# A change to a kernel

A Trainium2 kernel in raw Bass. Each change is traced through the code before it is run; then its result is given, and at the end why.

## The inputs

From the reference program:

~~~python
kernel_name = 'mk_gnn_preln_d4_gnn_r16_d4c8c2'
~~~

The reference program's inputs, by name, type and shape:

~~~text
x: float32 [6250, 128]
src: int32 [100000]
dst: int32 [100000]
L0_gnn_W: float32 [128, 128]
L0_gnn_attn_l: float32 [2, 64]
L0_gnn_attn_r: float32 [2, 64]
L0_gnn_bias: float32 [128]
L0_gnn_gamma: float32 [128]
L0_gnn_beta: float32 [128]
L1_gnn_W1: float32 [128, 256]
L1_gnn_att_src1: float32 [4, 64]
L1_gnn_att_dst1: float32 [4, 64]
L1_gnn_bias1: float32 [256]
L1_gnn_W2: float32 [256, 128]
L1_gnn_att_src2: float32 [1, 128]
L1_gnn_att_dst2: float32 [1, 128]
L1_gnn_bias2: float32 [128]
L2_gnn_W1l: float32 [128, 128]
L2_gnn_b1l: float32 [128]
L2_gnn_W1r: float32 [128, 128]
L2_gnn_W2l: float32 [128, 128]
L2_gnn_b2l: float32 [128]
L2_gnn_W2r: float32 [128, 128]
L3_gnn_Wq_w: float32 [128, 256]
L3_gnn_Wq_b: float32 [256]
L3_gnn_Wk_w: float32 [128, 256]
L3_gnn_Wk_b: float32 [256]
L3_gnn_Wo_w: float32 [1280, 128]
L3_gnn_Wo_b: float32 [128]
~~~

## The kernel

This version passes the check below. Parts that the changes do not touch are left out, as marked.

~~~python
import numpy as np
import concourse.bass as bass
from concourse import mybir
F32 = mybir.dt.float32
BF16 = mybir.dt.bfloat16
I32 = mybir.dt.int32
U32 = mybir.dt.uint32
I16 = mybir.dt.int16
ALU = mybir.AluOpType
ACT = mybir.ActivationFunctionType
AX = mybir.AxisListType.X
ds = bass.ds
P = 128
N = 6250
E = 100000
D = 128
NBLK = -(-N // P)
NPAD = NBLK * P
TAIL_NODES = N - (NBLK - 1) * P
ROWT = 7
ROWE = ROWT * P
# ... lines 22 to 28 stand in the diff
HALF = RING // 2
CHUNK = 16
NCHUNK = NT // CHUNK
GCOLS = 392
NEG = -1.0e38
# ... lines 34 to 40 stand in the diff
        self.sem = nc.alloc_semaphore(name)
        self.past = 0
    def ended(self, n):
        self.past += n
class Carve:
    def __init__(self, ap):
        self.ap = ap
        self.at = 0
    def take(self, shape, dt=F32):
        n = int(np.prod(shape))
        words = n if dt in (F32, I32, U32) else -(-n // 2)
        words += words % 2
        v = self.ap[:, self.at:self.at + words]
        self.at += words
        assert self.at <= self.ap.shape[1], (self.at, self.ap.shape)
        if dt != F32:
            v = v.bitcast(dt)
        v = v[:, 0:n]
        if len(shape) == 2:
            v = v.rearrange("p (a b) -> p a b", b=shape[1])
        elif len(shape) == 3:
            v = v.rearrange("p (a b c) -> p a b c", b=shape[1], c=shape[2])
        return v
class Mem:
    pass
def allocate(nc):
    m = Mem()
    def sb(name, free, dt=F32):
        return nc.alloc_sbuf_tensor(name, [P, free], dt)[:, :]
# ... lines 70 to 72 left out
    m.dst_f = sb("dst_f", NT)
# ... lines 74 to 78 left out
    m.ident_b = sb("ident_b", P, BF16)
    m.ones = sb("ones", P)
    m.zero = sb("zero", 512, BF16)
    m.mask = sb("mask", NBLK)
# ... lines 83 to 89 stand in the diff
    m.seg_start = sb("seg_start", ROWE)
    m.seg_inside = sb("seg_inside", ROWE)
    m.head_keep = sb("head_keep", ROWE)
# ... lines 93 to 100 stand in the diff
    m.agg = nc.alloc_psum_tensor("agg", [P, 2, 512], F32)[:, :, :]
    m.pa = nc.alloc_psum_tensor("pa", [P, 512], F32)[:, :]
    m.pb = nc.alloc_psum_tensor("pb", [P, 512], F32)[:, :]
    m.kv = nc.alloc_psum_tensor("kv", [P, 512], F32)[:, :]
    m.vs = nc.alloc_psum_tensor("vs", [P, 512], F32)[:, :]
    m.gathered = [Signal(nc, f"gathered{i}") for i in range(RING)]
    m.rows_ready = Signal(nc, "rows_ready")
    m.rows_free = Signal(nc, "rows_free")
    m.onehot_ready = Signal(nc, "onehot_ready")
    m.onehot_free = Signal(nc, "onehot_free")
    m.agg_done = Signal(nc, "agg_done")
    m.agg_free = Signal(nc, "agg_free")
    m.vec_to_pe = Signal(nc, "vec_to_pe")
# ... lines 114 to 116 left out
    m.stored = Signal(nc, "stored")
    m.loaded = Signal(nc, "loaded")
    m.idx_copied = Signal(nc, "idx_copied")
    m.vec_to_store = Signal(nc, "vec_to_store")
# ... lines 121 to 131 left out
    m.qk_loaded = Signal(nc, "qk_loaded")
    m.qk_used = Signal(nc, "qk_used")
    m.moved = Signal(nc, "moved")
    m.sums_read = Signal(nc, "sums_read")
# ... lines 136 to 143 stand in the diff
def flat(ap):
    return ap.rearrange("p a b -> p (a b)")
def split3(v, src, hi, mid, lo, rest):
    v.tensor_copy(hi, src)
    v.drain()
    v.tensor_tensor(rest, src, hi, ALU.subtract)
    v.drain()
    v.tensor_copy(mid, rest)
    v.drain()
    v.tensor_tensor(lo, rest, mid, ALU.subtract)
    v.drain()
def setup(nc, m, src, dst):
# ... lines 156 to 177 left out
    off = c2.take([64])
    ptr = c2.take([NBLK])
    zero_f = c2.take([1024])
    R = ROWS
    def rows(line, a, n, lead=0):
# ... lines 183 to 185 left out
    with nc.Block() as block:
        @block.sync
        def _(sp):
# ... lines 189 to 199 left out
            for H in (2, 4, 1):
                flat_line = m.inj_line[H].rearrange("(a b) c -> a (b c)", a=112)
                width = flat_line.shape[1]
# ... lines 203 to 227 left out
        def _(v):
# ... lines 229 to 254 left out
            for n, (what, to) in enumerate(((src_f, m.src_idx), (hi_f, m.src_hi), (dst_r, m.dst_f))):
                for k in range(ROWT):
                    ps = (m.pa, m.pb)[(n * ROWT + k) % 2]
# ... lines 258 to 286 left out
            v.drain().then_inc(m.vec_to_pe.sem, 1)
            v.wait_ge(m.agg_done.sem, 2)
            v.tensor_copy(tot, m.pb[:, 64:64 + NBLK])
            v.memset(off, 0.0)
            v.drain()
# ... lines 292 to 302 stand in the diff
            v.drain()
            v.tensor_tensor(tot, tot, ptr, ALU.add)
# ... lines 305 to 310 left out
        def _(pe):
            pe.wait_ge(m.pool_to_vec.sem, 1)
            for n, what in enumerate((src_f, hi_f, dst_r)):
                for k in range(ROWT):
                    ps = (m.pa, m.pb)[(n * ROWT + k) % 2]
# ... lines 316 to 323 left out
            with pe.Fori(0, NT // 16) as j:
                for half in range(2):
                    pe.wait_ge(m.onehot_ready.sem, 2 * j + half + 1)
                    for i in range(half * 8, half * 8 + 8):
                        last = pe.matmul(m.pa[:, 0:NBLK], lo_hot[:, i, :], hi_hot[:, i, :], start=False, stop=True,
                                         skip_group_check=True)
                    last.then_inc(m.onehot_free.sem, 1)
            pe.matmul(m.pa[:, 0:1], m.zero[:, 0:P], m.zero[:, 0:1], start=False, stop=True,
                      skip_group_check=True).then_inc(m.agg_done.sem, 1)
# ... lines 333 to 345 left out
class NodeSteps:
    def __init__(self, b, sig, per_block):
        self.b, self.sig, self.per, self.n = b, sig, per_block, 0
    def give(self, ins):
        ins.then_inc(self.sig.sem, 1)
        self.n += 1
    def wait(self, eng):
        self.n += 1
        eng.wait_ge(self.sig.sem, self.sig.past + self.b * self.per + self.n)
def vec_layer_norm(v, x, out, stat, to_act, from_act, extra=None):
    v.bn_stats(stat[:, 0:6], x)
    v.drain()
    v.bn_aggr(stat[:, 6:8], stat[:, 0:6])
    v.drain()
    v.tensor_scalar(stat[:, 8:9], stat[:, 7:8], EPS, None, ALU.add)
    to_act.give(v.drain())
    from_act.wait(v)
    v.reciprocal(stat[:, 10:11], stat[:, 9:10])
    v.drain()
    v.tensor_scalar(out, x, stat[:, 6:7], stat[:, 10:11], ALU.subtract, ALU.mult)
    v.drain()
def act_layer_norm(a, stat, to_vec, from_vec):
    from_vec.wait(a)
    to_vec.give(a.activation(stat[:, 9:10], stat[:, 8:9], ACT.Sqrt))
class Layout:
# ... lines 371 to 389 stand in the diff
            self.ks = c.take([257])
# ... lines 391 to 397 left out
            self.wk = c.take([256])
# ... lines 399 to 421 stand in the diff
    elif i == 1:
        W.take([264]); w2x = W.take([2, 130]); bias = W.take([256])
    elif i == 2:
# ... lines 425 to 437 stand in the diff
            sp.sem_inc(m.rows_ready.sem, RING)
            with sp.Fori(0, NT // RING) as j:
                for s in range(RING):
                    sp.wait_ge(m.gathered[s].sem, m.gathered[s].past + j * 16 + 16)
                    sp.sem_inc(m.rows_ready.sem, 1)
# ... lines 443 to 458 left out
        def _(v):
            if layer3:
# ... lines 461 to 463 left out
                v.tensor_copy(L.vss[0:1, :, 0:128], m.vs[0:1, 0:256].rearrange("p (a b) -> p a b", b=128))
# ... lines 465 to 556 stand in the diff
                    to_pe.give(v.drain())
# ... lines 558 to 603 stand in the diff
                        to_pe.give(v.drain())
                        from_pe.wait(v)
# ... lines 606 to 618 left out
                        for h in range(2):
                            v.tensor_scalar(L.qn[:, h * D:(h + 1) * D], L.qk[:, h * D:(h + 1) * D], L.rd[:, h:h + 1],
                                            None, ALU.mult)
                            v.tensor_scalar(L.ks[:, h * D:(h + 1) * D], L.qk[:, 256 + h * D:256 + (h + 1) * D],
                                            L.rd[:, 2 + h:3 + h], None, ALU.mult)
                        v.tensor_copy(L.ks[:, 256:257], m.mask[:, ds(b, 1)])
# ... lines 625 to 665 stand in the diff
                to_vec = NodeSteps(b, m.act_to_vec, n_va)
                from_vec = NodeSteps(b, m.vec_to_act, n_va)
                if with_self:
                    s.wait_ge(m.self_used.sem, m.self_used.past + b + 1)
                    s.dma_start(L.self_rows[:, 0:width], m.table[i][ds(b * P, P), :]).then_inc(m.self_loaded.sem, 16)
                if layer3:
                    s.wait_ge(m.qk_used.sem, m.qk_used.past + b + 1)
                    s.dma_start(flat(L.qt), m.q_line[ds(b * P, P), :]).then_inc(m.qk_loaded.sem, 16)
                    s.dma_start(L.ks, m.k_line[ds(b * P, P), :]).then_inc(m.qk_loaded.sem, 16)
                for _n in range({0: 2, 2: 1, 4: 1}.get(i, 0)):
                    act_layer_norm(s, L.stat, to_vec, from_vec)
                if i == 4:
                    from_vec.wait(s)
# ... lines 679 to 686 stand in the diff
                if i == 4:
                    s.dma_start(m.q_line[ds(b * P, P), :], flat(L.qt)).then_inc(m.qk_used.sem, 16)
                    s.dma_start(m.k_line[ds(b * P, P), :], L.ks).then_inc(m.qk_used.sem, 16)
            if i == 4:
                s.wait_ge(m.qk_used.sem, m.qk_used.past + NBLK * 32 + 1)
            if i == 8:
                s.dma_start(out[0:(NBLK - 1) * P, :].rearrange("(b p) d -> p b d", p=P)[TAIL_NODES:P],
                            m.x[TAIL_NODES:P, 0:NBLK - 1, :]).then_inc(m.stored.sem, 16)
                s.wait_ge(m.stored.sem, m.stored.past + NBLK * 16 + 16)
            else:
                s.wait_ge(m.stored.sem, m.stored.past + NBLK * 16)
        @block.tensor
# ... lines 699 to 705 stand in the diff
                pe.sem_inc(m.qk_used.sem, 1)
            if layer3:
                pe.wait_ge(m.sums_read.sem, m.sums_read.past + 1)
# ... lines 709 to 755 stand in the diff
                    from_vec.wait(pe)
                    to_vec.give(pe.matmul(m.pb[:, 0:264], L.ht[:, 0, :], w_x, start=True, stop=True))
                elif i == 1:
                    from_vec.wait(pe)
# ... lines 760 to 764 left out
                elif i in (3, 4):
# ... lines 766 to 771 left out
                    if i == 4:
                        from_vec.wait(pe)
                        to_vec.give(pe.transpose(m.pa[:, 0:P], L.hs, m.ident))
                        from_vec.wait(pe)
                        pe.matmul(m.pb[:, 0:256], L.ht[:, 0, :], L.wq, start=True, stop=True)
                        pe.matmul(m.pb[:, 256:512], L.ht[:, 0, :], L.wk, start=True, stop=True)
# ... lines 778 to 792 stand in the diff
                                         start=False, stop=True)
                    to_vec.give(last)
                    from_vec.wait(pe)
# ... lines 796 to 821 stand in the diff
    m.act_to_vec.ended(NBLK * n_va)
    m.vec_to_store.ended(NBLK)
# ... lines 824 to 830 stand in the diff
        m.qk_loaded.ended(32 * NBLK)
# ... lines 832 to 834 left out
def edge_weights(nc, m, i):
    H = (2, 4, 1)[i]
    with_self = i > 0
    c = Carve(m.shared)
    el = c.take([NT, H])
# ... lines 840 to 845 left out
    tab = c.take([3 * H, NBLK], BF16)
    tab_rest = c.take([H, NBLK])
    c.at = tail_at
# ... lines 849 to 853 left out
    last = c.take([8])
# ... lines 855 to 858 left out
    node_t = c.take([NBLK, H])
# ... lines 860 to 871 stand in the diff
    max_line, inj_line = m.max_line[H], m.inj_line[H]
    G = NBLK // 7
    with nc.Block() as block:
# ... lines 875 to 924 left out
        def _(v):
# ... lines 926 to 958 left out
            to_pe = [2 + n]
            from_pe = [n]
# ... lines 961 to 1011 left out
            v.drain().then_inc(m.vec_to_pool.sem, 1)
# ... lines 1013 to 1026 stand in the diff
            v.drain()
# ... lines 1028 to 1039 left out
            v.wait_ge(m.act_to_vec.sem, m.act_to_vec.past + (2 if with_self else 1))
            give_pe()
# ... lines 1042 to 1057 stand in the diff
            n = 0
            if with_self:
                s.wait_ge(m.vec_to_act.sem, m.vec_to_act.past + 1)
                s.activation(node_t, node_t, ACT.Exp).then_inc(m.act_to_vec.sem, 1)
# ... lines 1062 to 1065 left out
        def _(pe):
# ... lines 1067 to 1070 left out
            with pe.Fori(0, NCHUNK) as q:
                pe.wait_ge(m.lo_onehot.sem, m.lo_onehot.past + q + 1)
                for u in range(units):
                    ps = (m.pa, m.pb)[u % 2]
# ... lines 1075 to 1123 left out
def line(ap):
# ... lines 1125 to 1131 stand in the diff
    sd = c.take([NBLK])
    rstd = c.take([NBLK])
    w_x = c.take([132])
    att = c.take([2, D])
# ... lines 1136 to 1142 stand in the diff
        def _(sp):
            load = m.loaded.sem
            sp.wait_ge(m.vec_to_store.sem, m.vec_to_store.past + 1)
# ... lines 1146 to 1152 left out
            sp.wait_ge(m.vec_to_store.sem, m.vec_to_store.past + 2)
            sp.dma_start(m.table[0].rearrange("(b p) w -> p b w", p=P), tab).then_inc(m.stored.sem, 16)
            sp.wait_ge(m.stored.sem, m.stored.past + 16)
        @block.vector
        def _(v):
# ... lines 1158 to 1166 stand in the diff
            v.tensor_reduce(w_x[:, D:D + 4], prod.rearrange("p j (h c) -> p (j h) c", c=64), AX, ALU.add)
# ... lines 1168 to 1184 left out
            v.drain().then_inc(m.vec_to_act.sem, 1)
# ... lines 1186 to 1195 stand in the diff
        def _(s):
# ... lines 1197 to 1224 left out
def prepare(nc, m, i, a):
    L = Layout(m, i)
    W = L.wt
    tmp = Carve(m.shared)
    tmp.at = NBLK * D
# ... lines 1230 to 1317 left out
~~~

## The check

Each version is built for the chip and then run in the instruction-level simulator with its race detector on. The run must end, and the outputs must be finite and agree with the reference within bounds. A version can fail by a data race, a semaphore race, a deadlock, NaN or inf, wrong values, a read of memory that it has not written, or a refusal by the build. The simulator fills memory that was never written with NaN and refuses most reads of bytes that still belong to an earlier tile.

## Change 1, to the kernel above

~~~diff
--- before.py
+++ after.py
@@ -22,7 +22,7 @@
 ROWS = -(-E // ROWE)
 NT = ROWS * ROWT
 EPAD = NT * P
-LAST_TILE = E // P
+LAST_GROUP = E // (2 * P)
 FULL_ROWS = E // ROWE
 TAIL = E - FULL_ROWS * ROWE
 RING = 16
@@ -34,7 +34,6 @@
 EPS = 1e-5
 SLOPE = 0.2
 BIG_INDEX = 1 << 20
-OH_MATS = 48
 assert NT % RING == 0 and NT % CHUNK == 0 and E % P == 32 and GCOLS == 8 * NBLK
 class Signal:
     def __init__(self, nc, name):
@@ -83,7 +82,7 @@
     m.deg = sb("deg", NBLK)
     m.deg_inv = sb("deg_inv", NBLK)
     m.has = sb("has", NBLK)
-    m.first_tile = sb("first_tile", 64, I32)
+    m.first_group = sb("first_group", 64, I32)
     m.idx_stage = sb("idx_stage", RING, U32)
     m.start_idx = sb("start_idx", NBLK, U32)
     m.last_idx = sb("last_idx", NBLK, U32)
@@ -93,8 +92,8 @@
     m.row_neg = sb("row_neg", P)
     m.row_inside = sb("row_inside", P)
     m.alpha = sb("alpha", NBLK * 8)
-    m.w_self = sb("w_self", NBLK * 12)
-    m.edge_w = sb("edge_w", NT * 12)
+    m.w_self = sb("w_self", NBLK * 4)
+    m.edge_w = sb("edge_w", 4800)
     m.weights = sb("weights", 3200)
     m.post = sb("post", 2340)
     m.shared = sb("shared", 15600)
@@ -136,8 +135,8 @@
     m.lo_line = nc.dram_tensor("lo_line", [1, EPAD], BF16).ap()
     m.max_line = {H: nc.dram_tensor(f"max_line{H}_{k}", [EPAD, H], F32).ap() for k, H in enumerate((2, 4, 1))}
     m.inj_line = {H: nc.dram_tensor(f"inj_line{H}_{k}", [EPAD, 2 * H], F32).ap() for k, H in enumerate((2, 4, 1))}
-    widths = [390, 780, 387, 384, 384, 384, 768, 768, 768]
-    m.table = [nc.dram_tensor(f"table{i}", [NPAD, w], BF16).ap() for i, w in enumerate(widths)]
+    widths = [130, 260, 129, 128, 128, 128, 256, 256, 256]
+    m.table = [nc.dram_tensor(f"table{i}", [NPAD, w], F32).ap() for i, w in enumerate(widths)]
     m.q_line = nc.dram_tensor("q_line", [NBLK * P, 256], F32).ap()
     m.k_line = nc.dram_tensor("k_line", [NBLK * P, 257], F32).ap()
     return m
@@ -292,11 +291,11 @@
             v.tensor_tensor_scan(off[:, 1:NBLK + 1], m.ones[:, 0:NBLK], tot, 0.0, ALU.mult, ALU.add)
             v.drain()
             v.tensor_tensor(ptr, m.pb[:, 0:NBLK], off[:, 0:NBLK], ALU.add)
-            v.tensor_copy(m.first_tile, off)
+            v.tensor_copy(m.first_group, off)
             v.tensor_scalar(m.has, m.deg, 0.0, None, ALU.is_gt)
             v.tensor_scalar(m.deg_inv, m.deg, 1.0, None, ALU.max)
             v.drain()
-            v.tensor_scalar(m.first_tile, m.first_tile, 7, None, ALU.logical_shift_right)
+            v.tensor_scalar(m.first_group, m.first_group, 8, None, ALU.logical_shift_right)
             v.reciprocal(m.deg_inv, m.deg_inv)
             v.tensor_scalar(tot, m.has, -float(BIG_INDEX), float(BIG_INDEX), ALU.mult, ALU.add)
             v.tensor_tensor(off[:, 0:NBLK], ptr, m.deg, ALU.add)
@@ -371,19 +370,19 @@
     def __init__(self, m, i):
         c = Carve(m.shared)
         self.acc = c.take([NBLK, D])
-        self.rows_base = c.take([RING * 780], BF16)
-        self.oh = c.take([OH_MATS * P], BF16)
+        self.rows_base = c.take([RING * 260])
+        self.oh = c.take([2, P])
+        self.msg = c.take([2, 260])
         c = Carve(m.post)
         self.stat = c.take([16])
-        self.nd = c.take({0: [2, 65], 1: [4, 65]}.get(i, [1, 129]))
+        self.own = c.take([4, 65] if i == 1 else [1, 129])
         self.rd = c.take([4])
         self.o = c.take([256])
         self.hs = c.take([D])
-        self.rest = c.take([264])
         self.t = c.take([2, 129])
         self.ht = c.take([2, P])
-        self.tb = c.take([780], BF16)
-        self.self_rows = c.take([780], BF16)
+        self.tb = c.take([260])
+        self.self_rows = c.take([260])
         self.wt = Carve(m.weights)
         c = Carve(m.edge_w)
         if i >= 4:
@@ -399,23 +398,24 @@
             self.bqk = c.take([512])
             self.wo = c.take([10, D])
             self.bo = c.take([D])
-PARTS = [(0, 195), (0, 130), (0, 65)]
+def key_sums(pe, m, L):
+    for h in range(2):
+        pe.matmul(m.kv[:, h * 129:(h + 1) * 129], L.ks[:, h * D:(h + 1) * D], L.t[:, h, :],
+                  start=False, stop=True, skip_group_check=True)
+        pe.matmul(m.vs[0:1, h * D:(h + 1) * D], L.ks[:, 256:257], L.t[:, h, 0:D],
+                  start=False, stop=True, skip_group_check=True)
 def edge_pass(nc, m, i, a, out):
     heads = (2, 4, 1, 0, 0, 0, 0, 0, 0)[i]
     width = m.table[i].shape[1]
-    mats = max(1, 3 * heads)
-    slots = {1: 16, 3: 16, 6: 8, 12: 4}[mats]
+    cols = 129 if i == 2 else 65
+    weigh_rows = i in (0, 1)
     with_self = i in (1, 2)
+    layer3 = i >= 5
     L = Layout(m, i)
     rows = L.rows_base[:, 0:RING * width]
-    oh = L.oh
-    halves = [(0, 390), (1, 390)] if i == 1 else [(0, width)] if width <= 390 else [(0, 384), (1, 384)]
-    layer3 = i >= 5
-    c65 = 129 if i == 2 else 65
     n_va = (2, 0, 1, 0, 2, 0, 0, 0, 0)[i]
-    n_vp = {0: 2, 1: 2, 2: 0, 3: 2, 4: 5, 5: 2, 6: 2, 7: 2, 8: 2}[i]
+    n_vp = {0: 2, 1: 2, 2: 0, 3: 2, 4: 5, 5: 3, 6: 3, 7: 3, 8: 3}[i]
     n_pv = {0: 2, 1: 2, 2: 0, 3: 2, 4: 5, 5: 3, 6: 3, 7: 3, 8: 3}[i]
-    stores_out = i == 8
     W = L.wt
     if i == 0:
         w_x = W.take([264]); bias = W.take([D]); gamma = W.take([D]); beta = W.take([D])
@@ -425,13 +425,11 @@
         bias = W.take([D])
     elif i in (3, 4):
         w_l = W.take([D]); w_r = W.take([D]); bias = W.take([D])
-    if with_self:
-        W.take([1024 - W.at]) if W.at < 1024 else None
-        self_oh = W.take([12 * P], BF16)
-    def mat(slot_it, j):
-        return oh[:, ds((slot_it % slots) * (mats * P) + j * P, P)]
-    def row(slot, a0, n):
-        return rows[:, ds(slot * width + a0, n)]
+    def groups(eng, b):
+        return (eng.value_load(m.first_group[0:1, ds(b, 1)], min_val=0, max_val=LAST_GROUP),
+                eng.value_load(m.first_group[0:1, ds(b + 1, 1)], min_val=0, max_val=LAST_GROUP))
+    def row(t):
+        return rows[:, ds((t % RING) * width, width)]
     with nc.Block() as block:
         @block.sync
         def _(sp):
@@ -465,92 +463,96 @@
                 v.drain().then_inc(m.sums_read.sem, 1)
             if i in (0, 1):
                 nh, nc_ = ((4, 65), (1, 129))[i]
-                tbv = L.tb[:, 0:nh * 3 * nc_].rearrange("p (h k c) -> p h k c", k=3, c=nc_)
-                v.memset(tbv[:, :, :, nc_ - 1:nc_], 0.0)
-                v.drain()
-                v.memset(tbv[:, :, 0, nc_ - 1:nc_], 1.0)
+                tbv = L.tb[:, 0:nh * nc_].rearrange("p (h c) -> p h c", c=nc_)
+                v.memset(tbv[:, :, nc_ - 1:nc_], 1.0)
             if i in (4, 5, 6, 7):
                 v.memset(L.t[:, :, 128:129], 1.0)
             v.drain()
-            with v.Fori(0, NBLK) as b:
-                f0 = v.value_load(m.first_tile[0:1, ds(b, 1)], min_val=0, max_val=LAST_TILE)
-                f1 = v.value_load(m.first_tile[0:1, ds(b + 1, 1)], min_val=0, max_val=LAST_TILE)
+            def hot(b, g, s):
+                t = 2 * g + s
                 node = m.iota_n[:, ds(b * P, P)]
+                v.wait_ge(m.onehot_free.sem, m.onehot_free.past + 2 * (g + b) + s + 1)
+                if weigh_rows:
+                    v.tensor_scalar(L.oh[:, s, :], node, m.dst_f[:, ds(t, 1)], None, ALU.is_equal)
+                    v.wait_ge(m.rows_ready.sem, m.rows_ready.past + RING + t + 1)
+                    v.tensor_tensor(L.msg[:, s, 0:width].rearrange("p (h c) -> p h c", c=cols),
+                                    row(t).rearrange("p (h c) -> p h c", c=cols),
+                                    m.edge_w[:, ds(t * heads, heads)].unsqueeze(2).to_broadcast([P, heads, cols]),
+                                    ALU.mult).then_inc(m.onehot_ready.sem, 1)
+                elif heads:
+                    v.tensor_scalar(L.oh[:, s, :], node, m.dst_f[:, ds(t, 1)], m.edge_w[:, ds(t, 1)],
+                                    ALU.is_equal, ALU.mult).then_inc(m.onehot_ready.sem, 1)
+                else:
+                    v.tensor_scalar(L.oh[:, s, :], node, m.dst_f[:, ds(t, 1)], None,
+                                    ALU.is_equal).then_inc(m.onehot_ready.sem, 1)
+            def one_hots(b):
+                g0, g1 = groups(v, b)
+                with v.If(g1 > g0):
+                    with v.Fori(g0, g1) as g:
+                        hot(b, g, 0)
+                        hot(b, g, 1)
+                v.nop()
+                hot(b, g1, 0)
+                hot(b, g1, 1)
+            def node_part(b):
                 to_act = NodeSteps(b, m.vec_to_act, n_va)
                 from_act = NodeSteps(b, m.act_to_vec, n_va)
                 to_pe = NodeSteps(b, m.vec_to_pe, n_vp)
                 from_pe = NodeSteps(b, m.pe_to_vec, n_pv)
+                xb = flat(m.x[:, ds(b, 1), :])
+                hb = flat(m.h[:, ds(b, 1), :])
+                accb = flat(L.acc[:, ds(b, 1), :])
+                agg = flat(m.agg[:, ds(b % 2, 1), 0:width])
+                o = L.o[:, 0:D]
+                def next_norm(to):
+                    vec_layer_norm(v, xb, to, L.stat, to_act, from_act)
+                    v.tensor_scalar(to, to, 0.0, None, ALU.max)
+                    v.drain()
+                def staged_free():
+                    v.wait_ge(m.stored.sem, m.stored.past + b * 16)
                 if with_self:
-                    v.wait_ge(m.self_used.sem, m.self_used.past + b + 1)
-                    for j in range(mats):
-                        v.tensor_scalar(self_oh[:, j * P:(j + 1) * P], m.ident_b,
-                                        m.w_self[:, ds(b * mats + j, 1)], None, ALU.mult)
-                    v.drain().then_inc(m.self_ready.sem, 1)
-                def hot(t):
-                    v.wait_ge(m.onehot_free.sem, m.onehot_free.past + t + b + 1)
-                    for j in range(mats):
-                        last = v.tensor_scalar(mat(t + b, j), node, m.dst_f[:, ds(t, 1)],
-                                               m.edge_w[:, ds(t * mats + j, 1)] if heads else None,
-                                               ALU.is_equal, *([ALU.mult] if heads else []))
-                    last.then_inc(m.onehot_ready.sem, 1)
-                with v.If(f1 > f0):
-                    with v.Fori(f0, f1) as t:
-                        hot(t)
-                v.nop()
-                hot(f1)
+                    v.wait_ge(m.self_loaded.sem, m.self_loaded.past + b * 16 + 16)
+                    v.tensor_tensor(L.own, L.self_rows[:, 0:width].rearrange("p (h c) -> p h c", c=cols),
+                                    m.w_self[:, ds(b * heads, heads)].unsqueeze(2).to_broadcast([P, heads, cols]),
+                                    ALU.mult)
+                    v.drain().then_inc(m.self_used.sem, 1)
                 v.wait_ge(m.agg_done.sem, m.agg_done.past + b + 1)
                 if heads:
-                    hb = min(heads, 2)
-                    for bank, n in halves:
-                        v.tensor_reduce(L.nd[:, bank * 2:bank * 2 + hb, :],
-                                        m.agg[:, bank, 0:n].rearrange("p (h k c) -> p h c k", k=3, c=c65), AX, ALU.add)
-                else:
-                    for bank, n in halves:
-                        v.tensor_reduce(L.o[:, bank * D:bank * D + D],
-                                        m.agg[:, bank, 0:n].rearrange("p (k c) -> p c k", k=3), AX, ALU.add)
-                v.drain().then_inc(m.agg_free.sem, 1)
-                if heads:
-                    w = c65 - 1
-                    v.tensor_scalar(L.rd[:, 0:heads], L.nd[:, :, w], 0.5, None, ALU.max)
+                    w = cols - 1
+                    sums = agg.rearrange("p (h c) -> p h c", c=cols)
+                    if with_self:
+                        v.tensor_tensor(L.own, sums, L.own, ALU.add)
+                        v.drain().then_inc(m.agg_free.sem, 1)
+                        sums = L.own
+                    v.tensor_scalar(L.rd[:, 0:heads], sums[:, :, w], 0.5, None, ALU.max)
                     v.drain()
                     v.reciprocal(L.rd[:, 0:heads], L.rd[:, 0:heads])
                     v.drain()
                     for h in range(heads):
-                        v.tensor_scalar(L.o[:, h * w:(h + 1) * w], L.nd[:, h, 0:w], L.rd[:, h:h + 1], None, ALU.mult)
+                        v.scalar_tensor_tensor(L.o[:, h * w:(h + 1) * w], sums[:, h, 0:w], L.rd[:, h:h + 1],
+                                               bias[:, h * w:(h + 1) * w], ALU.mult, ALU.add)
+                    if with_self:
+                        v.drain()
+                    else:
+                        v.drain().then_inc(m.agg_free.sem, 1)
+                if i == 0:
+                    vec_layer_norm(v, o, o, L.stat, to_act, from_act)
+                    v.tensor_tensor(o, o, gamma, ALU.mult)
+                    v.tensor_tensor(L.hs, xb, beta, ALU.add)
                     v.drain()
-                    v.tensor_tensor(L.o[:, 0:heads * w], L.o[:, 0:heads * w], bias, ALU.add)
+                    v.tensor_tensor(xb, L.hs, o, ALU.add)
                     v.drain()
-                xb = flat(m.x[:, ds(b, 1), :])
-                hb_ = flat(m.h[:, ds(b, 1), :])
-                accb = flat(L.acc[:, ds(b, 1), :])
-                def next_norm():
-                    vec_layer_norm(v, xb, L.hs, L.stat, to_act, from_act)
-                    v.tensor_scalar(L.hs, L.hs, 0.0, None, ALU.max)
-                    v.drain()
-                def table_free():
-                    v.wait_ge(m.stored.sem, m.stored.past + b * 16)
-                def alphas(at, n):
-                    v.tensor_copy(m.alpha[:, ds(b * 2 * n, 2 * n)], m.pb[:, at:at + 2 * n])
-                if i == 0:
-                    vec_layer_norm(v, L.o[:, 0:D], L.o[:, 0:D], L.stat, to_act, from_act)
-                    v.tensor_tensor(L.o[:, 0:D], L.o[:, 0:D], gamma, ALU.mult)
-                    v.drain()
-                    v.tensor_tensor(L.o[:, 0:D], L.o[:, 0:D], beta, ALU.add)
-                    v.drain()
-                    v.tensor_tensor(xb, xb, L.o[:, 0:D], ALU.add)
-                    v.drain()
-                    next_norm()
-                    v.tensor_copy(hb_, L.hs)
+                    next_norm(L.hs)
+                    v.tensor_copy(hb, L.hs)
                     to_pe.give(v.drain())
                     from_pe.wait(v)
                     v.tensor_copy(L.ht[:, 0, :], m.pa[:, 0:P])
                     to_pe.give(v.drain())
-                    table_free()
+                    staged_free()
                     from_pe.wait(v)
-                    alphas(256, 4)
-                    tbv = L.tb.rearrange("p (h k c) -> p h k c", k=3, c=65)
-                    split3(v, m.pb[:, 0:256].rearrange("p (h c) -> p h c", c=64), tbv[:, :, 0, 0:64], tbv[:, :, 1, 0:64],
-                           tbv[:, :, 2, 0:64], L.rest[:, 0:256].rearrange("p (h c) -> p h c", c=64))
+                    v.tensor_copy(m.alpha[:, ds(b * 8, 8)], m.pb[:, 256:264])
+                    v.tensor_copy(L.tb[:, 0:260].rearrange("p (h c) -> p h c", c=65)[:, :, 0:64],
+                                  m.pb[:, 0:256].rearrange("p (h c) -> p h c", c=64))
                     v.drain().then_inc(m.vec_to_store.sem, 1)
                 elif i == 1:
                     v.scalar_tensor_tensor(L.o, L.o, SLOPE, L.o, ALU.mult, ALU.max)
@@ -558,46 +560,40 @@
                     from_pe.wait(v)
                     v.tensor_copy(flat(L.ht), m.pa[:, 0:256])
                     to_pe.give(v.drain())
-                    table_free()
+                    staged_free()
                     from_pe.wait(v)
-                    alphas(128, 1)
-                    tbv = L.tb[:, 0:387].rearrange("p (k c) -> p k c", c=129)
-                    split3(v, m.pb[:, 0:128], tbv[:, 0, 0:128], tbv[:, 1, 0:128], tbv[:, 2, 0:128], L.rest[:, 0:128])
+                    v.tensor_copy(m.alpha[:, ds(b * 2, 2)], m.pb[:, 128:130])
+                    v.tensor_copy(L.tb[:, 0:128], m.pb[:, 0:128])
                     v.drain().then_inc(m.vec_to_store.sem, 1)
                 elif i == 2:
-                    o = L.o[:, 0:D]
                     v.scalar_tensor_tensor(o, o, SLOPE, o, ALU.mult, ALU.max)
+                    v.tensor_tensor(L.hs, xb, hb, ALU.add)
                     v.drain()
-                    v.tensor_tensor(o, o, hb_, ALU.add)
+                    v.tensor_tensor(xb, L.hs, o, ALU.add)
                     v.drain()
-                    v.tensor_tensor(xb, xb, o, ALU.add)
-                    v.drain()
-                    next_norm()
-                    v.tensor_copy(hb_, L.hs)
-                    table_free()
-                    split3(v, L.hs, L.tb[:, 0:128], L.tb[:, 128:256], L.tb[:, 256:384], L.rest[:, 0:128])
+                    next_norm(hb)
                     v.drain().then_inc(m.vec_to_store.sem, 1)
                 elif i in (3, 4):
-                    own = hb_ if i == 3 else accb
-                    v.tensor_scalar(L.o[:, 0:D], L.o[:, 0:D], m.deg_inv[:, ds(b, 1)], None, ALU.mult)
-                    v.tensor_copy(L.hs, own)
+                    v.tensor_scalar(o, agg, m.deg_inv[:, ds(b, 1)], None, ALU.mult)
+                    v.tensor_copy(L.hs, hb if i == 3 else accb)
                     to_pe.give(v.drain())
                     from_pe.wait(v)
                     v.tensor_copy(flat(L.ht), m.pa[:, 0:256])
+                    v.drain().then_inc(m.agg_free.sem, 1)
                     to_pe.give(v.drain())
                     from_pe.wait(v)
-                    v.tensor_tensor(L.o[:, 0:D], m.pb[:, 0:D], bias, ALU.add)
+                    v.tensor_tensor(o, m.pb[:, 0:D], bias, ALU.add)
                     v.drain()
                     if i == 3:
-                        v.tensor_scalar(L.hs, L.o[:, 0:D], 0.0, None, ALU.max)
+                        v.tensor_scalar(accb, o, 0.0, None, ALU.max)
+                        v.drain().then_inc(m.vec_to_store.sem, 1)
+                    else:
+                        v.tensor_tensor(xb, xb, o, ALU.add)
                         v.drain()
-                        v.tensor_copy(accb, L.hs)
-                    else:
-                        v.tensor_tensor(xb, xb, L.o[:, 0:D], ALU.add)
-                        v.drain()
-                        next_norm()
+                        next_norm(L.hs)
                         for h in range(2):
                             v.tensor_copy(L.t[:, h, 0:D], L.hs)
+                        v.tensor_copy(hb, L.hs)
                         to_pe.give(v.drain())
                         from_pe.wait(v)
                         v.tensor_copy(L.ht[:, 0, :], m.pa[:, 0:P])
@@ -625,41 +621,39 @@
                         to_pe.give(v.drain())
                         from_pe.wait(v)
                         v.tensor_copy(flat(L.qt), m.pa[:, 0:256])
-                        v.drain()
-                    table_free()
-                    split3(v, L.hs, L.tb[:, 0:128], L.tb[:, 128:256], L.tb[:, 256:384], L.rest[:, 0:128])
-                    v.drain().then_inc(m.vec_to_store.sem, 1)
+                        v.drain().then_inc(m.vec_to_store.sem, 1)
                 else:
                     nb = 1 if i == 5 else 2
-                    v.tensor_scalar(L.o[:, 0:nb * D], L.o[:, 0:nb * D], m.deg_inv[:, ds(b, 1)], 0.5, ALU.mult, ALU.mult)
+                    v.tensor_scalar(L.o[:, 0:nb * D], agg, m.deg_inv[:, ds(b, 1)], 0.5, ALU.mult, ALU.mult)
+                    v.drain().then_inc(m.agg_free.sem, 1)
                     from_pe.wait(v)
                     nd = m.pb[:, 0:258].rearrange("p (h c) -> p h c", c=129)
                     v.reciprocal(L.rd[:, 0:2], nd[:, :, 128])
+                    if i < 8:
+                        staged_free()
                     v.drain()
                     for h in range(2):
                         prop = L.o[:, (h % nb) * D:(h % nb) * D + D]
                         v.scalar_tensor_tensor(L.t[:, h, 0:D], nd[:, h, 0:D], L.rd[:, h:h + 1], prop, ALU.mult, ALU.add)
                     to_pe.give(v.drain())
+                    if i < 8:
+                        v.drain().then_inc(m.vec_to_store.sem, 1)
                     from_pe.wait(v)
                     v.tensor_copy(flat(L.ht), m.pa[:, 0:256])
                     to_pe.give(v.drain())
-                    if i < 8:
-                        table_free()
-                        tbv = L.tb[:, 0:768].rearrange("p (h k c) -> p h k c", k=3, c=D)
-                        split3(v, L.t[:, :, 0:D], tbv[:, :, 0, :], tbv[:, :, 1, :], tbv[:, :, 2, :],
-                               L.rest[:, 0:256].rearrange("p (h c) -> p h c", c=D))
-                        v.drain().then_inc(m.vec_to_store.sem, 1)
-                        from_pe.wait(v)
-                        v.tensor_tensor(accb, accb, m.pb[:, 0:D], ALU.add)
-                        v.drain()
-                    else:
-                        from_pe.wait(v)
-                        v.tensor_tensor(L.hs, accb, m.pb[:, 0:D], ALU.add)
-                        v.drain()
-                        v.tensor_tensor(L.hs, L.hs, L.bo, ALU.add)
+                    from_pe.wait(v)
+                    v.tensor_tensor(accb, accb, m.pb[:, 0:D], ALU.add)
+                    to_pe.give(v.drain())
+                    if i == 8:
+                        v.tensor_tensor(L.hs, accb, L.bo, ALU.add)
                         v.drain()
                         v.scalar_tensor_tensor(xb, L.hs, 0.5, xb, ALU.mult, ALU.add)
                         v.drain().then_inc(m.vec_to_store.sem, 1)
+            one_hots(0)
+            with v.Fori(1, NBLK) as b:
+                one_hots(b)
+                node_part(b - 1)
+            node_part(NBLK - 1)
         @block.scalar
         def _(s):
             with s.Fori(0, NBLK) as b:
@@ -679,8 +673,16 @@
                     to_vec.give(s.activation(L.stat[:, 12:16], L.rd, ACT.Sqrt))
                 s.wait_ge(m.vec_to_store.sem, m.vec_to_store.past + b + 1)
                 if i < 8:
-                    s.dma_start(m.table[i + 1][ds(b * P, P), :],
-                                L.tb[:, 0:m.table[i + 1].shape[1]]).then_inc(m.stored.sem, 16)
+                    if i < 2:
+                        of = L.tb[:, 0:m.table[i + 1].shape[1]]
+                    elif i in (2, 4):
+                        of = flat(m.h[:, ds(b, 1), :])
+                    elif i == 3:
+                        of = flat(L.acc[:, ds(b, 1), :])
+                    else:
+                        of = L.t[:, :, 0:D]
+                    to = m.table[i + 1][ds(b * P, P), :]
+                    s.dma_start(to.rearrange("p (h c) -> p h c", c=D) if i > 4 else to, of).then_inc(m.stored.sem, 16)
                 else:
                     s.dma_start(out[ds(b * P, TAIL_NODES), :],
                                 flat(m.x[0:TAIL_NODES, ds(b, 1), :])).then_inc(m.stored.sem, 16)
@@ -699,7 +701,8 @@
         def _(pe):
             if i == 0:
                 pe.sem_inc(m.rows_free.sem, RING)
-            pe.sem_inc(m.onehot_free.sem, slots)
+            pe.sem_inc(m.onehot_free.sem, 2)
+            pe.sem_inc(m.agg_free.sem, 2)
             if with_self:
                 pe.sem_inc(m.self_used.sem, 1)
             if i >= 4:
@@ -709,47 +712,29 @@
             if 4 <= i < 8:
                 pe.matmul(m.kv[:, 0:258], m.zero[:, 0:P], m.zero[:, 0:258], start=True, stop=True)
                 pe.matmul(m.vs[:, 0:256], m.zero[:, 0:P], m.zero[:, 0:256], start=True, stop=True)
-            def accumulate(mats_of, row_of):
-                if heads:
-                    for h in range(heads):
-                        for k in range(3):
-                            n = (3 - k) * c65
-                            at = (h % 2) * 3 * c65
-                            last = pe.matmul(m.agg[:, h // 2, at:at + n], mats_of(3 * h + k), row_of(h * 3 * c65, n),
-                                             start=False, stop=True, skip_group_check=True)
-                else:
-                    for bank, n in halves:
-                        last = pe.matmul(m.agg[:, bank, 0:n], mats_of(0), row_of(bank * 384, n),
-                                         start=False, stop=True, skip_group_check=True)
-                return last
-            def fence():
-                return pe.matmul(m.agg[:, 0, 0:1], m.zero[:, 0:P], m.zero[:, 0:1], start=False, stop=True,
-                                 skip_group_check=True)
-            with pe.Fori(0, NBLK) as b:
-                f0 = pe.value_load(m.first_tile[0:1, ds(b, 1)], min_val=0, max_val=LAST_TILE)
-                f1 = pe.value_load(m.first_tile[0:1, ds(b + 1, 1)], min_val=0, max_val=LAST_TILE)
+            def sums(b):
+                g0, g1 = groups(pe, b)
+                bank = flat(m.agg[:, ds(b % 2, 1), 0:width])
+                pe.wait_ge(m.agg_free.sem, m.agg_free.past + b + 1)
+                pe.matmul(bank, m.zero[:, 0:P], m.zero[:, 0:width], start=True, stop=True)
+                def group(g):
+                    for s in range(2):
+                        t = 2 * g + s
+                        if not weigh_rows:
+                            pe.wait_ge(m.rows_ready.sem, m.rows_ready.past + RING + t + 1)
+                        pe.wait_ge(m.onehot_ready.sem, m.onehot_ready.past + 2 * (g + b) + s + 1)
+                        pe.matmul(bank, L.oh[:, s, :], L.msg[:, s, 0:width] if weigh_rows else row(t),
+                                  start=False, stop=True, skip_group_check=True).then_inc(m.onehot_free.sem, 1)
+                    return pe.matmul(bank[:, 0:1], m.zero[:, 0:P], m.zero[:, 0:1], start=False, stop=True,
+                                     skip_group_check=True)
+                with pe.If(g1 > g0):
+                    with pe.Fori(g0, g1) as g:
+                        group(g).then_inc(m.rows_free.sem, 2)
+                pe.nop()
+                group(g1).then_inc(m.agg_done.sem, 1)
+            def node_part(b):
                 to_vec = NodeSteps(b, m.pe_to_vec, n_pv)
                 from_vec = NodeSteps(b, m.vec_to_pe, n_vp)
-                pe.wait_ge(m.agg_free.sem, m.agg_free.past + b)
-                for bank, n in halves:
-                    pe.matmul(m.agg[:, bank, 0:n], m.zero[:, 0:P], m.zero[:, 0:n], start=True, stop=True)
-                if with_self:
-                    pe.wait_ge(m.self_ready.sem, m.self_ready.past + b + 1)
-                    pe.wait_ge(m.self_loaded.sem, m.self_loaded.past + b * 16 + 16)
-                    accumulate(lambda j: self_oh[:, j * P:(j + 1) * P], lambda at, n: L.self_rows[:, at:at + n])
-                    fence().then_inc(m.self_used.sem, 1)
-                def tile(t):
-                    pe.wait_ge(m.rows_ready.sem, m.rows_ready.past + RING + t + 1)
-                    pe.wait_ge(m.onehot_ready.sem, m.onehot_ready.past + t + b + 1)
-                    accumulate(lambda j: mat(t + b, j), lambda at, n: row(t % RING, at, n)
-                               ).then_inc(m.onehot_free.sem, 1)
-                with pe.If(f1 > f0):
-                    with pe.Fori(f0, f1) as t:
-                        tile(t)
-                        fence().then_inc(m.rows_free.sem, 1)
-                pe.nop()
-                tile(f1)
-                fence().then_inc(m.agg_done.sem, 1)
                 if i == 0:
                     from_vec.wait(pe)
                     to_vec.give(pe.transpose(m.pa[:, 0:P], L.hs, m.ident))
@@ -778,15 +763,12 @@
                         pe.matmul(m.pa[:, 256:384], L.ht[:, 0, :], L.wo[:, 0, :], start=True, stop=False)
                         to_vec.give(pe.matmul(m.pa[:, 256:384], L.ht[:, 0, :], L.wo[:, 5, :], start=False, stop=True))
                         from_vec.wait(pe)
-                        for h in range(2):
-                            pe.matmul(m.kv[:, h * 129:(h + 1) * 129], L.ks[:, h * D:(h + 1) * D], L.t[:, h, :],
-                                      start=False, stop=True, skip_group_check=True)
-                            pe.matmul(m.vs[0:1, h * D:(h + 1) * D], L.ks[:, 256:257], L.t[:, h, 0:D],
-                                      start=False, stop=True, skip_group_check=True)
+                        key_sums(pe, m, L)
                         pe.transpose(m.pa[:, 0:P], L.qn[:, 0:P], m.ident)
                         to_vec.give(pe.transpose(m.pa[:, P:2 * P], L.qn[:, P:2 * P], m.ident))
                 elif layer3:
                     pe.wait_ge(m.qk_loaded.sem, m.qk_loaded.past + b * 32 + 32)
+                    pe.wait_ge(m.vec_to_pe.sem, m.vec_to_pe.past + b * n_vp)
                     for h in range(2):
                         pe.matmul(m.pb[:, h * 129:(h + 1) * 129], L.qt[:, h, :], L.kvs[:, h, :], start=True, stop=False)
                         last = pe.matmul(m.pb[:, h * 129:(h + 1) * 129], m.ones[0:1, 0:P], L.vss[0:1, h, :],
@@ -796,26 +778,27 @@
                     pe.transpose(m.pa[:, 0:P], L.t[:, 0, 0:D], m.ident)
                     to_vec.give(pe.transpose(m.pa[:, P:2 * P], L.t[:, 1, 0:D], m.ident))
                     if i < 8:
-                        for h in range(2):
-                            pe.matmul(m.kv[:, h * 129:(h + 1) * 129], L.ks[:, h * D:(h + 1) * D], L.t[:, h, :],
-                                      start=False, stop=True, skip_group_check=True)
-                            pe.matmul(m.vs[0:1, h * D:(h + 1) * D], L.ks[:, 256:257], L.t[:, h, 0:D],
-                                      start=False, stop=True, skip_group_check=True)
+                        key_sums(pe, m, L)
                     from_vec.wait(pe)
                     pe.matmul(m.pb[:, 0:D], L.ht[:, 0, :], L.wo[:, i - 4, :], start=True, stop=False)
                     to_vec.give(pe.matmul(m.pb[:, 0:D], L.ht[:, 1, :], L.wo[:, i + 1, :], start=False, stop=True))
                     pe.matmul(m.kv[:, 400:401], m.zero[:, 0:P], m.zero[:, 0:1], start=False, stop=True,
                               skip_group_check=True).then_inc(m.qk_used.sem, 1)
-            pe.drain().then_inc(m.rows_free.sem, NT - LAST_TILE)
+            sums(0)
+            with pe.Fori(1, NBLK) as b:
+                sums(b)
+                node_part(b - 1)
+            node_part(NBLK - 1)
+            pe.drain().then_inc(m.rows_free.sem, NT - 2 * LAST_GROUP)
     for s in m.gathered:
         s.ended(NT // RING * 16)
     m.rows_ready.ended(NT + RING)
     m.rows_free.ended(NT)
     m.idx_copied.ended(NT // HALF)
-    m.onehot_ready.ended(NBLK + LAST_TILE)
-    m.onehot_free.ended(NBLK + LAST_TILE + slots)
+    m.onehot_ready.ended(2 * (NBLK + LAST_GROUP))
+    m.onehot_free.ended(2 * (NBLK + LAST_GROUP) + 2)
     m.agg_done.ended(NBLK)
-    m.agg_free.ended(NBLK)
+    m.agg_free.ended(NBLK + 2)
     m.vec_to_pe.ended(NBLK * n_vp)
     m.pe_to_vec.ended(NBLK * n_pv)
     m.vec_to_act.ended(NBLK * n_va)
@@ -824,7 +807,6 @@
     m.stored.ended(16 * NBLK)
     if with_self:
         m.self_used.ended(NBLK + 1)
-        m.self_ready.ended(NBLK)
         m.self_loaded.ended(16 * NBLK)
     if layer3:
         m.qk_used.ended(NBLK + 1)
@@ -860,12 +842,9 @@
     neg_deg = c.take([NBLK])
     stage_idx = c.take([8], U32)
     stage_val = c.take([7, 2 * H])
-    w_b = c.take([NBLK * H], BF16)
-    c = Carve(m.weights)
-    part = c.take([NT * H], BF16)
     alpha = m.alpha[:, 0:NBLK * 2 * H].rearrange("p (b j) -> p b j", j=2 * H)
-    w_self = m.w_self[:, 0:NBLK * 3 * H].rearrange("p (b h k) -> p b h k", h=H, k=3)
-    edge_w = m.edge_w[:, 0:NT * 3 * H].rearrange("p (t h k) -> p t h k", h=H, k=3)
+    w_self = m.w_self[:, 0:NBLK * H].rearrange("p (b h) -> p b h", h=H)
+    edge_w = m.edge_w[:, 0:NT * H].rearrange("p (t h) -> p t h", h=H)
     unit = 8 // H
     units = CHUNK // unit
     R = ROWS
@@ -1013,14 +992,7 @@
             if with_self:
                 v.drain().then_inc(m.vec_to_act.sem, 1)
                 v.wait_ge(m.act_to_vec.sem, m.act_to_vec.past + 1)
-                wb = w_b.rearrange("p (b h) -> p b h", h=H)
-                for k in range(3):
-                    v.tensor_copy(wb, node_t)
-                    v.drain()
-                    v.tensor_copy(w_self[:, :, :, k], wb)
-                    if k < 2:
-                        v.tensor_tensor(node_t, node_t, wb, ALU.subtract)
-                    v.drain()
+                v.tensor_copy(w_self, node_t)
             v.wait_ge(m.loaded.sem, m.loaded.past + 16)
             for j in range(2 * H):
                 v.tensor_tensor(inj[0:R, :, j], inj[0:R, :, j], m.seg_start[0:R, :], ALU.mult)
@@ -1042,16 +1014,8 @@
             for h in range(H):
                 for k in range(ROWT):
                     wait_pe()
-                    v.tensor_copy(el[:, k:NT:ROWT, h], (m.pa, m.pb)[(from_pe[0] + 1) % 2][:, 0:R])
+                    v.tensor_copy(edge_w[:, k:NT:ROWT, h], (m.pa, m.pb)[(from_pe[0] + 1) % 2][:, 0:R])
                     give_pe()
-            elf = el.rearrange("p a b -> p (a b)")
-            for k in range(3):
-                v.tensor_copy(part, elf)
-                v.drain()
-                v.tensor_copy(edge_w[:, :, :, k], part.rearrange("p (a b) -> p a b", b=H))
-                if k < 2:
-                    v.tensor_tensor(elf, elf, part, ALU.subtract)
-                v.drain()
             v.drain()
         @block.scalar
         def _(s):
@@ -1125,7 +1089,7 @@
     return ap.rearrange("(o d) -> o d", o=1)
 def table_init(nc, m, a):
     c = Carve(m.shared)
-    tab = c.take([NBLK, 390], BF16)
+    tab = c.take([NBLK, 130])
     stats = c.take([6])
     mv_b = c.take([2])
     mv = c.take([NBLK, 2])
@@ -1136,7 +1100,6 @@
     prod = c.take([2, D])
     stage = c.take([D])
     ht = c.take([P])
-    rest = c.take([2, 64])
     whole = N // P
     with nc.Block() as block:
         @block.sync
@@ -1158,9 +1121,7 @@
             v.memset(m.x[:, whole, :], 0.0)
             v.drain().then_inc(m.vec_to_store.sem, 1)
             tv = tab.rearrange("p b (g c) -> p b g c", c=65)
-            v.memset(tv[:, :, :, 64:65], 0.0)
-            v.drain()
-            v.memset(tv[:, :, 0:6:3, 64:65], 1.0)
+            v.memset(tv[:, :, :, 64:65], 1.0)
             v.wait_ge(m.loaded.sem, m.loaded.past + 96)
             v.tensor_tensor(prod, att, w_x[:, 0:D].unsqueeze(1).to_broadcast([P, 2, D]), ALU.mult)
             v.drain()
@@ -1186,10 +1147,9 @@
             with v.Fori(0, NBLK) as b:
                 v.wait_ge(m.pe_to_vec.sem, m.pe_to_vec.past + b + 1)
                 ps = flat(m.agg[:, ds(b % 2, 1), :])
-                t1 = flat(tab[:, ds(b, 1), :]).rearrange("p (h k c) -> p h k c", k=3, c=65)
+                t1 = flat(tab[:, ds(b, 1), :]).rearrange("p (h c) -> p h c", c=65)
                 v.tensor_copy(m.alpha[:, ds(b * 4, 4)], ps[:, D:D + 4])
-                split3(v, ps[:, 0:D].rearrange("p (h c) -> p h c", c=64), t1[:, :, 0, 0:64], t1[:, :, 1, 0:64],
-                       t1[:, :, 2, 0:64], rest)
+                v.tensor_copy(t1[:, :, 0:64], ps[:, 0:D].rearrange("p (h c) -> p h c", c=64))
                 v.drain().then_inc(m.agg_free.sem, 1)
             v.drain().then_inc(m.vec_to_store.sem, 1)
         @block.scalar
~~~

### Trace

1. Hunks in order.
- Constants: `LAST_GROUP = E // (2 * P)` replaces `LAST_TILE`; `OH_MATS` goes.
- `allocate`: `first_group`; `w_self` NBLK*4, `edge_w` 4800; tables become F32 with widths 130, 260, 129, 128, 128, 128, 256, 256, 256.
- `setup`: shift by 8 instead of 7.
- `Layout`: F32 `rows_base`, `oh` [2, P], `msg` [2, 260]; `own`, `tb`, `self_rows`; `nd` and `rest` go.
- `edge_pass` head: `key_sums`, `groups`, `row`, `n_vp` 3 for layers 5 to 8.
- Vector: groups of two tiles, two `agg` banks, `node_part` one block late; `self_used` now incremented by Vector.
- Scalar: stores come from `tb`, `h`, `acc` or `t`.
- Tensor: `sums(b)`, then `node_part(b - 1)`; an extra `vec_to_pe` wait; new totals in `ended`.
- `edge_weights`: `w_self` and `edge_w` written directly. `table_init`: F32 `tab`, `split3` gone.

2. Sizes. NBLK = 49, ROWS = 112, NT = 784. `shared` in Layout: 6272 + 4160 + 256 + 520 = 11208 of 15600. `post`: 16 + 260 + 4 + 256 + 128 + 258 + 256 + 260 + 260 = 1698 of 2340 at i = 1. `edge_w` needs 784*4 = 3136 for H = 4; the operands of layers 4 to 8 carved from it are partly left out, so that total cannot be formed. `tab` needs 49*130 = 6370 words against 9555 before. SBUF use shrinks by `edge_w` 9408 to 4800.

3. Group range. `off[49]` is 100000; shifted by 8 it gives 390, and LAST_GROUP is 390. Group 390 is tiles 780 and 781; tile 781 holds the last 32 edges. Tiles taken in before a block's first edge or after its last meet `ALU.is_equal` with another node and become zero columns of the one-hot. `off` is memset over all 64 columns, so `first_group` reads written bytes.

4. One-hot ring. Block b covers g0..g1 inclusive and the next starts at that g1, so g + b groups precede (b, g). Trip one, g = 0, s = 0: Vector waits for past + 1, and `pe.sem_inc(m.onehot_free.sem, 2)` meets it. The next group's s = 0 waits for past + 3: two initial plus the first matmul, the last reader of slot 0. A middle trip b = 5, g = 40, s = 1 waits for past + 92: 90 matmuls done, the 90th of which used slot 1. The last is 2*(48 + 390) + 2 = 878, and the total is 878 + 2, as `ended` has it.

5. Does `onehot_ready` cover both operands when it sits on the `msg` multiply? `oh` is written by the preceding Vector instruction; the Trainium skill's PSUM page gives Vector's queue as strict FIFO, and the later instruction carries the increment on its completion. The multiply does not read `oh`, so no same-engine read-after-write arises. Both `oh[s]` and `msg[s]` are behind the same `onehot_free` wait.

6. Row ring. For i = 0, 1 Vector reads `row(t)` after `rows_ready` reaches past + RING + t + 1; the multiply increments `onehot_ready`, the matmul follows, and the fence raises `rows_free` by 2. So a slot is freed only after Vector's read. For other layers the matmul itself waits on `rows_ready`. The closing group of a block is not freed because the next block reads it again. Frees: 390*2 = 780, plus NT - 780 = 4 at the end, total 784. At most tiles 2g, 2g+1 are held in a ring of 16, so the gather (its issue lines left out) is not starved by the pair.

7. Banks. PE waits `agg_free` past + b + 1 with 2 given at the start: b = 0 and 1 pass; b = 2 needs 3, the release of block 0, same bank. Vector reads bank (b-1)%2 while PE fills b%2. The start=True zero matmul covers `width` columns and clears only its own bank's bits, so the following start=False matmuls accumulate. Width 260 fp32 fits a 2 KiB bank. Every i has exactly one release: i = 0 after the `stt`, with_self after the add, 3/4 after `L.ht`, 5 to 8 after `L.o`. Totals 49 + 2.

8. Could the software pipeline lock up? Vector order is one_hots(b), node_part(b-1); PE order is sums(b), node_part(b-1). sums(b) needs the release of block b-2, made by Vector in node_part(b-2), before one_hots(b). In layers 5 to 8 PE's node_part(b) waits for past + 3b, given by Vector in node_part(b-1), which needs only PE's node_part(b-1), already behind. Scalar's block b waits for `self_used` or `qk_used` from node part b-1. No cycle.

9. The extra wait guards a new hazard: PE could write `m.pb[:, h*129...]` for block b while Vector reads `m.pb[:, 0:D]` for `accb`. `pe.wait_ge(m.vec_to_pe.sem, m.vec_to_pe.past + b * n_vp)` with gives for `t`, `ht` and `accb` (3) closes it. In layers 0, 1, 3, 4 the first `pa`/`pb` write follows `from_vec.wait(pe)`, given after Vector's last read of the previous block.

10. `agg_free` and `self_used` now have two incrementing engines. Can either engine's increment meet one wait? Vector's first `agg_free` comes after `agg_done`, hence after PE's initial 2. Vector's first `self_used` needs `self_loaded`, whose DMA Scalar issues after waiting for PE's initial 1. All are ordered. `self_rows` is reloaded only after Vector's drained read.

11. Stores. `tb` (i = 0, 1) is rewritten after `staged_free()`, past + 16b. `L.t` (5 to 7) is stored by DMA and rewritten after the same wait, placed before the `scalar_tensor_tensor`; PE's transposes and `key_sums` of the previous block precede the `pb` matmul that Vector awaited. `h` and `acc` have a distinct slice per block and need no wait. The store of i = 4 takes `hb`, written from `L.hs` and drained before `vec_to_store`. Its `qt`/`ks` reuse guard is in lines left out and not altered.

12. Arithmetic and operands. i = 0: o*gamma + (xb + beta) equals the old order; `L.hs` is consumed behind a drain before `next_norm(L.hs)`. i = 2: `next_norm(hb)` reads xb, after hb was consumed. Denominator columns: `tb` column 64 or 128 and `tab` column 64 are set to 1.0, so each sum carries the weight total. i = 1 indexes `edge_w` at t*4, matching the [NT, 4] view. Each Vector instruction takes at most one PSUM tensor: `sums` with `bias` or `own`, `nd` with `prop`, `m.pb` with `accb`. The `edge_w` copy writes k, k+7, ... for k = 0..6, all 784 tiles. Unsplit fp32 operands replace three-way bf16 splits with no rounding of the stored data.

13. `flat(m.agg[:, ds(b % 2, 1), 0:width])` merges a size-1 axis with a partial row; every element stays in one bank, so the access is legal.

14. Forecast: the version should pass. The riskiest new access is PE's early write to `pb` in layers 5 to 8, closed by the `vec_to_pe` wait at past + b * n_vp. Remaining doubt is in unseen users of the resized buffers.

Verdict before the run: it passes the check (chance of passing: 77 in 100).

### Result

The version passed the check.

## Why change 1 passed

A near version failed with a data race:

~~~text
PsumBankConflict: PSUM bank conflict (core 0): PE WRITE(pb) and the earlier DVE READ(pb) both use PSUM bank 3, partitions 0-31, and nothing orders them: the earlier instruction is DVE instruction #14286 and engine PE is only synchronized with DVE instructions through #14285.
Prior Instruction I-7564 : DVE TensorTensor out=[dt.float32@shared_set:R[DVE_tmp_7569][[15600, 128], [1, 128]]] in=[dt.float32@shared_set:R[DVE_tmp_7569][[15600, 128], [1, 128]], dt.float32@pb_set:[[512, 128], [1, 128]]] op=AluOpType.add 
[cut]
~~~

From that version to this one:

~~~diff
--- before.py
+++ after.py
@@ -415,5 +415,5 @@
     rows = L.rows_base[:, 0:RING * width]
     n_va = (2, 0, 1, 0, 2, 0, 0, 0, 0)[i]
-    n_vp = {0: 2, 1: 2, 2: 0, 3: 2, 4: 5, 5: 2, 6: 2, 7: 2, 8: 2}[i]
+    n_vp = {0: 2, 1: 2, 2: 0, 3: 2, 4: 5, 5: 3, 6: 3, 7: 3, 8: 3}[i]
     n_pv = {0: 2, 1: 2, 2: 0, 3: 2, 4: 5, 5: 3, 6: 3, 7: 3, 8: 3}[i]
     W = L.wt
@@ -644,5 +644,5 @@
                     from_pe.wait(v)
                     v.tensor_tensor(accb, accb, m.pb[:, 0:D], ALU.add)
-                    v.drain()
+                    to_pe.give(v.drain())
                     if i == 8:
                         v.tensor_tensor(L.hs, accb, L.bo, ALU.add)
@@ -769,4 +769,5 @@
                 elif layer3:
                     pe.wait_ge(m.qk_loaded.sem, m.qk_loaded.past + b * 32 + 32)
+                    pe.wait_ge(m.vec_to_pe.sem, m.vec_to_pe.past + b * n_vp)
                     for h in range(2):
                         pe.matmul(m.pb[:, h * 129:(h + 1) * 129], L.qt[:, h, :], L.kvs[:, h, :], start=True, stop=False)
~~~

The easiest place to break is the peeled end of the pipeline in layers 5 to 7. In each of these layers Vector's last read of `m.pb` in a block is `v.tensor_tensor(accb, accb, m.pb[:, 0:D], ALU.add)`, and PE's next node part starts by writing `m.pb`. Inside the loop, PE's `sums(b)` waits for one-hots that Vector issues after `node_part(b - 2)`, so PE's following `node_part(b - 1)` is held back. After the loop, `node_part(NBLK - 1)` follows `node_part(NBLK - 2)` with no `sums` between.

The near version gave only two `vec_to_pe` signals, the last before the add. Its message fits: PE's write to `pb` conflicts with DVE #14286, the add, and PE is synchronized only through #14285. The block is not named; the peeled end is likely.

Here `to_pe.give(v.drain())` follows the add and PE waits for `m.vec_to_pe.past + b * n_vp`, 144 at b = 48: three gives for each of 48 blocks. In the earlier kernel, one-hots of block b came after block b-1's whole node part, which protected it.

The deciding rule is the message's: two engines on one PSUM bank and partitions must be ordered. The Trainium skill's PSUM page agrees, by bank and quadrant.

On a chip. No chip run of this version is shown, and a pass in the simulator leaves that open.

The trace in hindsight. Step 9 decided it, with the right wait and the right read. It did not see that the one-hot waits already cover the loop, so that the added wait is needed at the peeled last block.

Step 8 is false where it says node_part(b-1) "needs only PE's node_part(b-1)": Vector also waits for `agg_done`, and for i < 8 `staged_free()` waits for Scalar's store. Neither makes a cycle, so its conclusion stands.

Step 12's "equals the old order" holds only in algebra: the sum is reassociated, so fp32 rounding can differ, and the pass shows only that the result stays within the bounds. Step 3's "zero columns" are zero rows of `L.oh`, which has the edges on its partitions; its conclusion stands. Step 5 infers completion order from a FIFO queue. Steps 2, 6 and 11 name left-out lines; step 3's 100000 also rests on some. The pass settles, for the simulator, the `edge_w` space, the ring and the `qt`/`ks` reuse.

To carry over. When a loop is software-pipelined with a peeled last step, check each PSUM bank rewritten between consecutive node parts there, where the waits of the removed stage no longer order the other engine's last read.
